# A change to a kernel

A Trainium2 kernel in raw Bass. Each change is traced through the code before it is run; then its result is given, and at the end why.

## The inputs

The reference program's inputs, by name, type and shape:

~~~text
x: float32 [1250, 1024]
src: int32 [41250]
dst: int32 [41250]
edge_weight: float32 [41250]
L0_gnn_bias: float32 [1024]
L0_mix_W_qkv: float32 [1024, 3072]
L0_mix_qn_w: float32 [1024]
L0_mix_kn_w: float32 [1024]
L0_mix_W_out: float32 [1024, 1024]
L0_mix_b_out: float32 [1024]
L0_ffn_norm_scale: float32 [1024]
L0_ffn_gate_w: float32 [1024, 8]
L0_ffn_gate_b: float32 [8]
L0_ffn_mlp1_w: float32 [8, 1024, 512]
L0_ffn_mlp1_b: float32 [8, 512]
L0_ffn_mlp2_w: float32 [8, 256, 1024]
L0_ffn_mlp2_b: float32 [8, 1024]
~~~

## The kernel

This version passes the check below. Parts that the changes do not touch are left out, as marked.

~~~python
from contextlib import ExitStack
import concourse.bass as bass
from concourse import mybir
F32 = mybir.dt.float32
F16 = mybir.dt.float16
I32 = mybir.dt.int32
U32 = mybir.dt.uint32
ALU = mybir.AluOpType
ACT = mybir.ActivationFunctionType
AX = mybir.AxisListType
ENG = mybir.EngineType
P = 128
N, D = 1250, 1024
TT = 125
NT = N // TT
KT = D // P
HEADS = 16
PAIRS = HEADS // 2
AT_UNITS = PAIRS * NT // 2
E, HID = 8, 256
BIAS = 2 * HID + D
NE = 41250
CHUNKS = -(-NE // P)
LAST_ROWS = CHUNKS - 2 * P
WIN = 16
WINDOWS = D // WIN
G = 8
KV_GROUPS, Q_GROUPS = 3 * NT, 3 * KT
GROUPS = KV_GROUPS + Q_GROUPS
STEPS = (GROUPS + 2) * G
assert GROUPS * G >= CHUNKS + WINDOWS - 1
GRP = [(0, 418), (418, 416), (834, 416)]
GW = 418
AW = 2 * TT
PIECE = 2048
N_PIECE_Q, N_PIECE_O, N_PIECE_1, N_PIECE_2 = 4, 4, 16, 8
PIECES = 32
BLOCKS = (2 * N + E * (P - 1)) // P
SLOTS = BLOCKS * P
SX = 32.0
SW = 256.0
ST = 16.0
EPS_LN, EPS_Q, EPS_T = 1e-5, 1e-6, 1e-5
XNT_AT = 0
A_AT = 40000
B_AT = A_AT + 65536
C_AT = B_AT + 32768
S_AT = C_AT + 32768
TOP = 212800
def build_gps_layer(nc, x, src, dst, edge_weight, gnn_bias, w_qkv, qn_w, kn_w, w_flat, b_out,
                    norm_scale, gate_w, gate_b, mlp1_b, mlp2_b, out):
    scratch = lambda name, shape, dt: nc.dram_tensor(name, shape, dt, kind="Internal").ap()
    split_dram = scratch("split_dram", [2, PIECES, P, PIECE], F16)
    wg_dram = scratch("wg_dram", [2, D * D], F16)
    t_dram = scratch("t_dram", [N, D], F32)
    base_dram = scratch("base_dram", [N, D], F32)
    y_dram = scratch("y_dram", [SLOTS, D], F32)
    with ExitStack() as ctx:
        arena = ctx.enter_context(nc.sbuf_tensor("arena", [P, TOP // 4], F32))
        bank = [ctx.enter_context(nc.psum_tensor(f"bank{b}", [P, 512], F32)) for b in range(8)]
        sem = lambda name: ctx.enter_context(nc.semaphore(name))
        def view(at, shape, dt=F32):
            size = 2 if dt == F16 else 4
            n = 1
            for s in shape:
                n *= s
            assert at % 4 == 0 and at + n * size <= TOP, (at, shape)
            v = arena[:, at // 4:at // 4 + -(-n * size // 4)]
            if dt != F32:
# ... lines 70 to 77 left out
            def __init__(self, at, end):
                self.at, self.end = at, end
            def __call__(self, shape, dt=F32):
                n = 2 if dt == F16 else 4
                for s in shape:
                    n *= s
                v = view(self.at, shape, dt)
                self.at += -(-n // 32) * 32
                assert self.at <= self.end, (self.at, self.end)
                return v
        S = Place(S_AT, TOP)
# ... lines 89 to 118 left out
        C = Place(C_AT, S_AT)
# ... lines 120 to 130 left out
        B = Place(B_AT, C_AT)
# ... lines 132 to 147 left out
        wo = view(B_AT, [2, KT, D], F16)
        acc_part = view(table_at, [2, WINDOWS // 8, 8 * P], F16)
        T = Place(table_at, TOP)
# ... lines 151 to 156 left out
        wg = view(C_AT, [2, KT, D], F16)
# ... lines 158 to 160 left out
        C = Place(C_AT, S_AT)
        bias = C([3 * BIAS])
        T = C
# ... lines 164 to 172 left out
        R = Place(24576, A_AT)
# ... lines 174 to 194 left out
        gate_w_ready = sem("gate_w_ready"); t_whole = sem("t_whole");
        kv_mm = sem("kv_mm"); k_sq = sem("k_sq"); kw_ready = sem("kw_ready"); k_hi = sem("k_hi")
        k_ss = sem("k_ss"); k_sd = sem("k_sd"); k_rs = sem("k_rs"); v_hi = sem("v_hi")
        v_lo = sem("v_lo"); kv_used = sem("kv_used")
        hot_ready = sem("hot_ready"); hot_key = sem("hot_key"); step_mm = sem("step_mm"); acc_done = sem("acc_done")
        dve_step = sem("dve_step"); act_step = sem("act_step"); pool_step = sem("pool_step")
        kvb_zero = sem("kvb_zero"); kvb_ready = sem("kvb_ready"); kvf_hi = sem("kvf_hi")
        wq_in = [sem(f"wq_in{h}") for h in range(2)]
        q_mm = sem("q_mm"); q_evac = sem("q_evac"); q_split = sem("q_split")
        eps_mm = sem("eps_mm"); eps_ready = sem("eps_ready")
        at_mm = sem("at_mm"); at_f = sem("at_f"); at_hi = sem("at_hi"); at_done = sem("at_done")
        acc_hi = sem("acc_hi"); acc_lo = sem("acc_lo")
        acc_out = sem("acc_out")
        wg_in = sem("wg_in"); wo_in = sem("wo_in"); mixc_in = sem("mixc_in"); mixc_ready = sem("mixc_ready")
        xm_in = [sem(f"xm_in{h}") for h in range(2)]
        xb_ready = sem("xb_ready"); mix_mm = sem("mix_mm"); x1_ready = sem("x1_ready"); x1_half = sem("x1_half")
        xn2_ready = sem("xn2_ready"); base_ready = sem("base_ready")
        base_out = [sem(f"base_out{h}") for h in range(2)]
        sd2_ready = sem("sd2_ready"); stat2_ready = sem("stat2_ready")
        t_ready = sem("t_ready")
        t_out = [sem(f"t_out{h}") for h in range(2)]
        tt_psum = sem("tt_psum"); tt_hi = sem("tt_hi"); tt_done = sem("tt_done")
        gate_mm = sem("gate_mm"); gate_done = sem("gate_done")
# ... lines 218 to 220 left out
        w_slot_in = sem("w_slot_in"); expert_ready = sem("expert_ready")
        row_in = [sem(f"row_in{h}") for h in range(2)]; idx_ready = sem("idx_ready")
        rt_psum = sem("rt_psum"); rt_hi = sem("rt_hi"); rt_done = sem("rt_done")
        h_mm = sem("h_mm"); h_evac = sem("h_evac"); glu_ready = sem("glu_ready"); sg_ready = sem("sg_ready")
# ... lines 225 to 230 left out
        START = 1
        class Steps:
            def __init__(self, eng, s):
                self.eng, self.s, self.base, self.n = eng, s, 0, 0
            def done(self, ins):
                self.n += 1
                ins.then_inc(self.s, 1)
                self.eng.wait_ge(self.s, self.base + self.n)
            def enter(self, i, per):
                self.start = self.base + self.n if not hasattr(self, "start") else self.start
                self.base, self.n, self.per = self.start + i * per, 0, per
            def leave(self, iters):
                assert self.n == self.per, (self.n, self.per)
                self.base, self.n = self.start + iters * self.per, 0
                del self.start
        def apart(eng):
            eng.sem_inc(passed, 1)
        def tok(i, n=TT):
            return bass.ds(i * TT, n)
# ... lines 250 to 254 left out
        def tile_dma(eng, to, frm, s):
            for a, b in ((0, 112), (112, TT)):
                eng.dma_start(to[a:b], frm[a:b]).then_inc(s, 16)
        def row_of(rows3, i):
            return rows3[bass.ds(i, 1)].rearrange("o p d -> (o p) d")
        block = ctx.enter_context(nc.Block())
        @block.sync
        def _(sp):
# ... lines 263 to 271 left out
            def load_x(i, h):
                sp.wait_ge(xn_ready, i - 1)
                tile_dma(sp, xs[h], row_of(x_rows, i), x_in[h])
            def load_wkv(m, h):
                if not (isinstance(m, int) and m < 2):
                    sp.wait_ge(part_lo, m - 1)
                sp.dma_start(stage[h], wkv_rows[bass.ds(m, 1), :, D:3 * D].rearrange("o p c -> (o p) c")).then_inc(stage_in[h], 16)
# ... lines 279 to 291 left out
            def ask(m, h):
                if isinstance(m, int) and m < 2:
                    sp.wait_ge(part_lo, KT - 1 + m)
                else:
                    sp.wait_ge(piece_done, m - 1)
                sp.dma_start(stage[h], w_flat[bass.ds(m, 1)].rearrange("o p c -> (o p) c")).then_inc(stage_in[h], 16)
            def store(m, h):
                sp.wait_ge(piece_done, m + 1)
                for hl in range(2):
                    sp.dma_start(split_dram[hl, bass.ds(m, 1)].rearrange("o p c -> (o p) c"), part[h][:, hl, :]).then_inc(part_out[h], 16)
            ask(0, 0)
            sp.wait_ge(xt_done, 2 + NT)
            sp.dma_start(knw, kn_w.partition_broadcast(P)).then_inc(knw_in, 16)
            ask(1, 1)
            with sp.Fori(0, N_PIECE_Q // 2 - 1) as t:
                for h in range(2):
                    store(2 * t + h, h)
                    ask(2 * t + h + 2, h)
            m0 = N_PIECE_Q - 2
            with sp.Fori(0, (PIECES - N_PIECE_Q) // 2 - KT // 2) as t:
                for h in range(2):
                    store(m0 + 2 * t + h, h)
                    ask(m0 + 2 * t + h + 2, h)
            m1 = m0 + (PIECES - N_PIECE_Q) - KT
            for h in range(2):
                sp.wait_ge(part_out[h], 32 * N_PIECE_Q // 2)
            def load_wq(t, h):
                for hl in range(2):
                    sp.dma_start(wq[h][:, hl, :, :], split_dram[hl, bass.ds(t, 1), :, h * D:(h + 1) * D].rearrange("o p (k c) -> (o p) k c", c=P)).then_inc(wq_in[h], 16)
            sp.wait_ge(kv_used, START + NT)
            for h in range(2):
                load_wq(0, h)
            with sp.Fori(0, KT // 2 - 1) as t:
                for h in range(2):
                    store(m1 + 2 * t + h, h)
                    ask(m1 + 2 * t + h + 2, h)
                for h in range(2):
                    sp.wait_ge(q_mm, 6 * t + 3 * h + 3)
                    load_wq(t + 1, h)
            for h in range(2):
                store(PIECES - 4 + h, h)
                ask(PIECES - 2 + h, h)
            for h in range(2):
                store(PIECES - 2 + h, h)
            for h in range(2):
                sp.wait_ge(part_out[h], 32 * PIECES // 2)
            sp.wait_ge(eps_mm, 3)
            for hl in range(2):
                for m in range(N_PIECE_O):
                    sp.dma_start(wo[:, hl, 2 * m:2 * m + 2, :], split_dram[hl, N_PIECE_Q + m].rearrange("p (k c) -> p k c", c=D)).then_inc(wo_in, 16)
            wg_win = wg_dram.rearrange("l (w m c) -> l m w c", m=P, c=P)
            for k in range(KT):
                sp.wait_ge(acc_lo, k + 1)
                for hl in range(2):
                    sp.dma_start(wg_win[hl, :, 8 * k:8 * k + 8, :], acc_part[:, hl, k, :].rearrange("p (w c) -> p w c", c=P)).then_inc(acc_out, 16)
            sp.wait_ge(acc_out, 16 * 2 * KT)
            for hl in range(2):
                sp.dma_start(wg[:, hl, :, :], wg_dram[hl].rearrange("(k p c) -> p k c", p=P, c=D)).then_inc(wg_in, 16)
            sp.dma_start(bias_b, gnn_bias.partition_broadcast(P)).then_inc(mixc_in, 16)
            sp.dma_start(tm[1], b_out.partition_broadcast(P)).then_inc(mixc_in, 16)
            sp.dma_start(scale_b, norm_scale.partition_broadcast(P)).then_inc(mixc_in, 16)
            sp.dma_start(gate_bias, gate_b.partition_broadcast(P)).then_inc(mixc_in, 16)
            sp.dma_start(gate_f, gate_w).then_inc(mixc_in, 16)
            def load_expert(e, s):
                w1, w2 = eslot[e % 3]
                for hl in range(2):
                    for m in range(2):
                        sp.dma_start(w1[:, hl, m * PIECE:(m + 1) * PIECE], split_dram[hl, N_PIECE_Q + N_PIECE_O + 2 * e + m]).then_inc(s, 16)
                    sp.dma_start(w2[:, hl, :], split_dram[hl, N_PIECE_Q + N_PIECE_O + N_PIECE_1 + e]).then_inc(s, 16)
            tile_dma(sp, xm[0], x_rows[0], xm_in[0])
            tile_dma(sp, xm[1], x_rows[1], xm_in[1])
            def store_mixed(i, h):
                sp.wait_ge(t_ready, i + 1)
                tile_dma(sp, row_of(t_rows, i), tm[h], t_out[h])
                sp.wait_ge(base_ready, i + 1)
                tile_dma(sp, row_of(base_rows, i), xm[h], base_out[h])
            with sp.Fori(0, NT // 2 - 1) as t:
                for h in range(2):
                    store_mixed(2 * t + h, h)
# ... lines 371 to 376 left out
            def load_bias(e, s):
                at = e % 3 * BIAS
                sp.dma_start(bias[:, at:at + 2 * HID], mlp1_b[e * 2 * HID:(e + 1) * 2 * HID].partition_broadcast(P)).then_inc(s, 16)
                sp.dma_start(bias[:, at + 2 * HID:at + BIAS], mlp2_b[e * D:(e + 1) * D].partition_broadcast(P)).then_inc(s, 16)
            sp.wait_ge(mix_mm, 2 * NT)
            load_bias(0, w_slot_in)
            sp.wait_ge(w_slot_in, 128)
            sp.sem_inc(expert_ready, 1)
            for h in range(2):
                sp.wait_ge(base_out[h], 16 * NT)
                sp.wait_ge(t_out[h], 16 * NT)
            sp.sem_inc(t_whole, 1)
            sp.wait_ge(gate_done, START + NT)
            for e in (1, 2):
                load_expert(e, w_slot_in)
                load_bias(e, w_slot_in)
                sp.wait_ge(w_slot_in, 128 * (e + 1))
                sp.sem_inc(expert_ready, 1)
            for i in range(NT):
                tile_dma(sp, cb[i], base_rows[i], c_base_in)
            sp.wait_ge(count_in, 1)
            for e in range(3, E):
                done = sp.value_load(base_i[0:1, e - 2:e - 1], min_val=1, max_val=BLOCKS)
# ... lines 400 to 410 left out
        def _(pool):
# ... lines 412 to 438 left out
            def piece_lo(t, h, a=0, b=PIECE):
                if a == 0:
                    pool.wait_ge(part_hi, KT + 2 * t + h + 1)
                ins = pool.tensor_tensor(part[h][:, 1, a:b], stage[h][:, a:b], part[h][:, 0, a:b], ALU.subtract)
                if b == PIECE:
                    ins.then_inc(piece_done, 1)
            for h in range(2):
                piece_lo(0, h)
            with pool.Fori(0, NT) as t:
                for h in range(2):
                    piece_lo(1 + t, h)
            pool.wait_ge(kv_used, START + NT)
            for t_ in kvb:
                pool.memset(t_, 0.0).then_inc(kvb_zero, 1)
            st.done(pool.memset(head_mask, 0.0))
            for a in (0, 64):
                pool.memset(head_mask[a:a + 64, a:a + 64], 1.0).then_inc(kvb_zero, 1)
            pool.wait_ge(kvb_zero, 4)
            st.done(pool.memset(qss, 0.0))
            for h in range(2):
                piece_lo(NT + 1, h)
            with pool.Fori(0, KT // 2) as t:
                for u in range(6):
                    h, g = divmod(u, 3)
# ... lines 463 to 475 left out
            def attend_lo(j, g, unit):
                pool.wait_ge(at_hi, unit + 1)
                pool.tensor_tensor(ut[:, 1, j, bass.ds(g * AW, AW)], att[j % 2], ut[:, 0, j, bass.ds(g * AW, AW)],
                                   ALU.subtract).then_inc(at_done, 1)
            for j in range(PAIRS):
                attend_lo(j, 0, j)
            pool.wait_ge(mixc_in, 80)
            pool.tensor_tensor(bias_b, bias_b, tm[1], ALU.add).then_inc(mixc_ready, 1)
            pool.wait_ge(mixc_ready, 1)
            def mix_in(i, h, t):
                pool.wait_ge(xm_in[h], 32 * (t + 1))
                pool.tensor_tensor(xm[h][0:TT], xm[h][0:TT], bias_b[0:TT], ALU.add).then_inc(xb_ready, 1)
            def mix_out(i, h):
                pool.wait_ge(xn2_ready, i + 1)
                pool.tensor_tensor(xm[h][0:TT], xm[h][0:TT], xn2[0:TT], ALU.add).then_inc(base_ready, 1)
# ... lines 491 to 510 left out
            def gather(b, s):
                pool.tensor_copy(row_idx[s], tok_of[:, bass.ds(b, 1)]).then_inc(idx_ready, 1)
                pool.wait_ge(idx_ready, b + 1)
                apart(pool)
                pool.indirect_dma_start(out=rows[s], out_offset=None, in_=t_dram,
                                        in_offset=bass.IndirectOffsetOnAxis(ap=row_idx[s], axis=0)).then_inc(row_in[s], 16)
            gather(0, 0)
            gather(1, 1)
# ... lines 519 to 535 left out
        def _(pe):
# ... lines 537 to 547 left out
            def table_column(c):
                for r in range(3):
                    n = rows_of[r]
                    lhs, rhs = (ones[0:n, :], win_pick) if c == 3 else ((key_c, lo_c, ew)[c][0:n, r, :], pick)
                    mm = pe.matmul(bank[4 + c][:, 0:STEPS], lhs, rhs[0:n, r, :], start=(r == 0), stop=(r == 2))
                mm.then_inc(table_mm, 1)
            def xt_tile(i, h):
                pe.wait_ge(xn_ready, i + 1)
                pe.wait_ge(xt_done, i + 1)
                for k in range(KT):
                    mm = pe.transpose(bank[2 * h + k // 4][:, (k % 4) * TT:(k % 4 + 1) * TT], xn[h][0:TT, k * P:(k + 1) * P], ident[0:TT, 0:TT])
                mm.then_inc(xt_psum, 1)
# ... lines 560 to 573 left out
            def kv_unit(i, b, c0):
                for k in range(KT):
                    for n, (l, r) in enumerate(((0, 0), (0, 1), (1, 0))):
                        mm = pe.matmul(bank[b][0:TT, :], xt[:, l, k, tok(i)], wkv[:, r, k, c0:c0 + 512],
                                       start=(k == 0 and n == 0), stop=(k == KT - 1 and n == 2))
                mm.then_inc(kv_mm, 1)
            def kv_sums():
                for p in range(PAIRS):
                    for l, r in ((0, 0), (0, 1), (1, 0)):
                        mm = pe.matmul(bank[3 + p // 3][:, (p % 3) * 130:(p % 3) * 130 + 129], kt_[l][0:TT, p * P:(p + 1) * P],
                                       vt_[r][0:TT, p, 0:129], start=False, stop=False, skip_group_check=True)
                mm.then_inc(kv_used, 1)
            def steps(n, h):
                pe.wait_ge(hot_ready, n + 1)
                pe.wait_ge(acc_done, START + G * n)
                for j in range(G):
                    o = bank[6 + j // 4][:, (j % 4) * P:(j % 4 + 1) * P]
                    pe.matmul(o, one_hot[h][:, 1, :, j], one_hot[h][:, 0, :, j], start=True, stop=False)
                    mm = pe.matmul(o, one_hot[h][:, 2, :, j], one_hot[h][:, 0, :, j], start=False, stop=True)
                    if j % 4 == 3:
                        mm.then_inc(step_mm, 1)
            def kv_tile(i, s, first=False):
                kv_unit(i, 0, 0)
                if not first:
                    pe.wait_ge(v_lo, 2 * i)
                    kv_sums()
                steps(3 * i, s % 2)
                kv_unit(i, 1, 512)
                kv_unit(i, 2, 1024)
                steps(3 * i + 1, (s + 1) % 2)
                pe.wait_ge(kw_ready, 2 * i + 2)
                kv_unit(i, 1, 1536)
                steps(3 * i + 2, (s + 2) % 2)
            kv_tile(0, 0, True)
            kv_tile(1, 3)
            with pe.Fori(1, NT // 2) as t:
                for h in range(2):
                    kv_tile(2 * t + h, 3 * h)
            pe.wait_ge(v_lo, 2 * NT)
            kv_sums()
            with pe.Fori(0, KT // 2) as t:
                for u in range(6):
                    h, g = divmod(u, 3)
                    a, n = GRP[g]
                    if g == 0:
                        pe.wait_ge(wq_in[h], 32 * (t + 1))
                    pe.wait_ge(q_evac, START + 6 * t + max(u - 2, 0))
                    for k in range(KT):
                        for c, (l, r) in enumerate(((0, 0), (1, 0), (0, 1))):
                            mm = pe.matmul(bank[u % 3][:, 0:n], wq[h][:, l, k, :], xt[:, r, k, a:a + n],
                                           start=(k == 0 and c == 0), stop=(k == KT - 1 and c == 2))
                    mm.then_inc(q_mm, 1)
                    steps(KV_GROUPS + 6 * t + u, u % 2)
            pe.wait_ge(q_split, START + 9 * KT)
            pe.wait_ge(q_evac, START + 3 * KT)
            pe.wait_ge(kvb_ready, 1)
            for g in range(3):
                pe.matmul(bank[g][:, 0:GRP[g][1]], ones, qss[:, g, 0:GRP[g][1]], start=True, stop=True).then_inc(eps_mm, 1)
            def attend_unit(j, g, unit):
                o = bank[2 + j % 2]
                pe.wait_ge(at_f, START + (max(unit - 1, 0) if isinstance(unit, int) else unit - 1))
                for at, w in ((0, kvb), (256, ksb)):
                    for c, (l, r) in enumerate(((0, 0), (1, 0), (0, 1))):
                        mm = pe.matmul(o[:, at:at + AW], w[l][:, j, :], ut[:, r, j, bass.ds(g * AW, AW)], start=(c == 0), stop=(c == 2))
                mm.then_inc(at_mm, 1)
            pe.wait_ge(eps_ready, 3)
            for j in range(PAIRS):
                attend_unit(j, 0, j)
            pe.wait_ge(wo_in, 16 * 2 * N_PIECE_O)
            def mix_tile(i, h, t, attend=True):
                if h == 0:
                    pe.wait_ge(at_done, START + PAIRS * (t + 1))
                for half in range(2):
                    c0 = half * 512
                    if not (isinstance(i, int) and i == 0):
                        pe.wait_ge(x1_half, 2 * i - 1 + half)
                    for m, (a_, w_) in enumerate(((ut, wo), (xt, wg))):
                        if m == 1 and isinstance(i, int) and i == 0 and half == 0:
                            pe.wait_ge(wg_in, 32)
                        for k in range(KT):
                            for c, (l, r) in enumerate(((0, 0), (0, 1), (1, 0))):
                                mm = pe.matmul(bank[half][0:TT, :], a_[:, l, k, tok(i)], w_[:, r, k, c0:c0 + 512],
                                               start=(m == 0 and k == 0 and c == 0), stop=(m == 1 and k == KT - 1 and c == 2))
                        if m == 1:
                            mm.then_inc(mix_mm, 1)
                        if attend:
                            j = 4 * h + 2 * half + m
                            attend_unit(j, t + 1, PAIRS * (t + 1) + j)
            def gate_tile(i, h):
                pe.wait_ge(t_ready, i + 1)
                for k in range(KT):
                    mm = pe.transpose(bank[4 + k // 4][:, (k % 4) * TT:(k % 4 + 1) * TT], tm[h][0:TT, k * P:(k + 1) * P], ident[0:TT, 0:TT])
                mm.then_inc(tt_psum, 1)
            def gate_logits(i):
                pe.wait_ge(tt_done, i + 1)
                pe.wait_ge(gate_done, START + i)
                for k in range(KT):
                    for c, (l, r) in enumerate(((0, 0), (0, 1), (1, 0))):
                        mm = pe.matmul(bank[6][0:TT, 0:E], tt[:, l, k, :], gate_hl[:, r, k * E:(k + 1) * E],
                                       start=(k == 0 and c == 0), stop=(k == KT - 1 and c == 2))
                mm.then_inc(gate_mm, 1)
            mix_tile(0, 0, 0)
            mix_tile(1, 1, 0)
            gate_tile(0, 0)
            pe.wait_ge(gate_w_ready, 1)
            with pe.Fori(1, NT // 2 - 1) as t:
                for h in range(2):
                    i = 2 * t + h
# ... lines 682 to 684 left out
            for h in range(2):
                i = NT - 2 + h
                mix_tile(i, h, NT // 2 - 1, attend=False)
                gate_logits(i - 2)
                gate_tile(i - 1, 1 - h)
# ... lines 690 to 699 left out
            def row_T(b, s, q):
                pe.wait_ge(row_in[s], 16 * (q + 1))
                for k in range(KT):
                    mm = pe.transpose(bank[2 + 2 * s + k // 4][:, (k % 4) * P:(k % 4 + 1) * P], rows[s][:, k * P:(k + 1) * P], ident)
                mm.then_inc(rt_psum, 1)
            def up(b, s, off, half):
                if half == 0:
                    pe.wait_ge(rt_done, b + 1)
                    pe.wait_ge(h_evac, b)
                for k in range(4 * half, 4 * half + 4):
                    for c, (l, r) in enumerate(((0, 0), (0, 1), (1, 0))):
                        mm = pe.matmul(bank[6][:, :], rowT[s][:, l, k, :], arena16[:, bass.ds(off + (r * KT + k) * 512, 512)],
                                       start=(k == 0 and c == 0), stop=(k == KT - 1 and c == 2))
                if half == 1:
                    mm.then_inc(h_mm, 1)
            def act_T(b):
                pe.wait_ge(act_ready, b + 1)
                for k in range(2):
                    mm = pe.transpose(bank[7][:, k * P:(k + 1) * P], act[:, k * P:(k + 1) * P], ident)
                mm.then_inc(at_psum, 1)
            def down(b):
                off = pe.value_load(blk_i[0:1, bass.ds(b, 1)], min_val=0, max_val=TOP // 2 - 12288)
                pe.wait_ge(a_done, b + 1)
                pe.wait_ge(y_ready, START + b)
                for half in range(2):
                    for k in range(2):
                        for c, (l, r) in enumerate(((0, 0), (0, 1), (1, 0))):
                            mm = pe.matmul(bank[half][:, :], actT[:, l, k, :], arena16[:, bass.ds(off + 8192 + r * 2048 + k * D + half * 512, 512)],
                                           start=(k == 0 and c == 0), stop=(k == 1 and c == 2))
                mm.then_inc(y_mm, 1)
            def expert_block(b, s, q, first=False, last=False):
                off = pe.value_load(blk_i[0:1, bass.ds(b, 1)], min_val=0, max_val=TOP // 2 - 12288)
                need = pe.value_load(exp_i[0:1, bass.ds(b, 1)], min_val=0, max_val=E)
                if not last:
                    row_T(b + 1, 1 - s, q + s)
                pe.wait_ge(expert_ready, need + 1)
                up(b, s, off, 0)
                if not first:
                    act_T(b - 1)
                up(b, s, off, 1)
                if not first:
                    down(b - 1)
# ... lines 742 to 752 left out
        def _(act_e):
# ... lines 754 to 758 left out
            def xt_copy(i, h):
                a_.wait_ge(xt_psum, i + 1)
                apart(a_)
                for b in range(2):
                    a_.activation(xt[:, 0, 4 * b:4 * b + 4, tok(i)], bank[2 * h + b][:, 0:4 * TT].rearrange("p (k n) -> p k n", n=TT), ACT.Copy).then_inc(xt_hi, 1)
            def ln_sqrt(i, h):
                a_.wait_ge(stat_ready, i + 1)
                a_.activation(ln_sd[0:TT, h, :], ln_mv[0:TT, h, 1:2], ACT.Sqrt, bias=eps_x[0:TT], scale=1.0 / (SX * SX)).then_inc(sd_ready, 1)
            def wkv_hi(m, h, t):
                a_.wait_ge(stage_in[h], 16 * (t + 1))
                apart(a_)
                a_.activation(wkv[:, 0, bass.ds(m, 1), :].rearrange("p o c -> p (o c)"), stage[h], ACT.Copy, scale=SW).then_inc(part_hi, 1)
# ... lines 771 to 779 left out
            def piece_hi(t, h):
                a_.wait_ge(stage_in[h], 16 * (KT // 2 + t + 1))
                a_.activation(stage[h], stage[h], ACT.Copy, scale=SW).then_inc(piece_scaled, 1)
                a_.wait_ge(piece_scaled, 2 * t + h + 1)
                if not (isinstance(t, int) and t == 0):
                    a_.wait_ge(part_out[h], 32 * t)
                a_.activation(part[h][:, 0, :], stage[h], ACT.Copy).then_inc(part_hi, 1)
            for h in range(2):
                piece_hi(0, h)
            def k_half(i, c):
                a_.wait_ge(kv_mm, 4 * i + c + 1)
                a_.activation(junk[0:TT], bank[c][0:TT, :], ACT.Square, accum_out=tiny[0:TT, c:c + 1]).then_inc(k_sq, 1)
                a_.wait_ge(kw_ready, 2 * i + c + 1)
                a_.activation(kt_[0][0:TT, c * 512:(c + 1) * 512], kw[0:TT], ACT.Relu).then_inc(k_hi, 1)
            def v_half(i, c):
                a_.wait_ge(kv_mm, 4 * i + 3 + c)
                a_.activation(vt_[0][0:TT, 4 * c:4 * c + 4, 0:P], bank[2 - c][0:TT, :].rearrange("p (a b) -> p a b", b=P),
                              ACT.Copy, scale=tiny[0:TT, 4:5]).then_inc(v_hi, 1)
            def kv_tile(i, t, h):
                k_half(i, 0)
                piece_hi(1 + 2 * t + h, 0)
                k_half(i, 1)
                a_.wait_ge(k_ss, i + 1)
                a_.activation(tiny[0:TT, 3:4], tiny[0:TT, 2:3], ACT.Sqrt, bias=eps_k[0:TT], scale=2.0 ** -20).then_inc(k_sd, 1)
                a_.wait_ge(k_rs, i + 1)
                v_half(i, 0)
                piece_hi(1 + 2 * t + h, 1)
                v_half(i, 1)
            with a_.Fori(0, NT // 2) as t:
                for h in range(2):
                    kv_tile(2 * t + h, t, h)
            a_.wait_ge(kv_used, START + NT)
            a_.wait_ge(kvb_zero, 4)
            for p in range(PAIRS):
# ... lines 814 to 820 left out
            with a_.Fori(0, KT // 2) as t:
                for u in range(6):
# ... lines 823 to 828 left out
                    if u % 3 == 0:
                        piece_hi(12 + t, u // 3)
            a_.wait_ge(hot_ready, GROUPS + 2)
            for g in range(3):
                a_.wait_ge(eps_mm, g + 1)
# ... lines 834 to 837 left out
            def attend_hi(j, g, unit):
                a_.wait_ge(at_f, START + unit + 1)
                apart(a_)
                a_.activation(ut[:, 0, j, bass.ds(g * AW, AW)], att[j % 2], ACT.Copy).then_inc(at_hi, 1)
            def mix_sqrt(i, h):
                a_.wait_ge(stat2_ready, 2 * i + 1)
                a_.activation(ln_sd[0:TT, h, :], ln_mv[0:TT, h, 1:2], ACT.Sqrt, bias=eps_b[0:TT]).then_inc(sd2_ready, 1)
                a_.wait_ge(stat2_ready, 2 * i + 2)
                a_.activation(tiny[0:TT, 1:2], tiny[0:TT, 0:1], ACT.Sqrt, bias=eps_t[0:TT], scale=1.0 / (ST * ST)).then_inc(sd2_ready, 1)
            def tt_copy(i):
                a_.wait_ge(tt_psum, i + 1)
                a_.wait_ge(gate_mm, START + i)
                for b in range(2):
                    a_.activation(tt[:, 0, 4 * b:4 * b + 4, :], bank[4 + b][:, 0:4 * TT].rearrange("p (k n) -> p k n", n=TT), ACT.Copy).then_inc(tt_hi, 1)
            def mix_period(i, h, t, attend=True, first=False):
                if attend:
                    for j in range(4 * h, 4 * h + 4):
                        attend_hi(j, t + 1, PAIRS * (t + 1) + j)
                if not first:
                    tt_copy(i - 1)
                mix_sqrt(i, h)
# ... lines 859 to 870 left out
            def row_hi(b, s, first=False):
                a_.wait_ge(rt_psum, b + 1)
                if not first:
                    a_.wait_ge(h_mm, b - 1)
                for q in range(2):
                    a_.activation(rowT[s][:, 0, 4 * q:4 * q + 4, :], bank[2 + 2 * s + q][:, :].rearrange("p (k n) -> p k n", n=P), ACT.Copy).then_inc(rt_hi, 1)
            def act_hi(b):
                a_.wait_ge(at_psum, b + 1)
                a_.wait_ge(y_mm, b)
                a_.activation(actT[:, 0, :, :], bank[7][:, 0:2 * P].rearrange("p (k n) -> p k n", n=P), ACT.Copy).then_inc(a_hi, 1)
            def sigmoid(b):
                a_.wait_ge(glu_ready, b + 1)
                a_.wait_ge(act_ready, b)
                a_.activation(sg, glu, ACT.Sigmoid, scale=1.702).then_inc(sg_ready, 1)
            def store_y(b, s):
                a_.wait_ge(y_ready, START + b + 1)
                a_.dma_start(y_dram[bass.ds(b * P, P), :], ysb[s]).then_inc(y_out[s], 16)
# ... lines 888 to 907 left out
        def _(v):
# ... lines 909 to 938 left out
            def read_table():
                v.wait_ge(table_mm, 5)
                st.done(v.tensor_copy(win_f, bank[7][:, 0:STEPS]))
                v.scalar_tensor_tensor(key16, win_f, -float(P), bank[4][:, 0:STEPS], ALU.mult, ALU.add)
                v.tensor_copy(lo16, bank[5][:, 0:STEPS])
                st.done(v.tensor_scalar(wsc, bank[6][:, 0:STEPS], SW, None, ALU.mult))
                st.done(v.tensor_copy(whi, wsc))
                v.tensor_tensor(wlo, wsc, whi, ALU.subtract)
                v.tensor_scalar(win_at, win_f, float(P), None, ALU.mult).then_inc(table_done, 1)
                v.wait_ge(table_done, 1)
            def stats(i, h, t):
                v.wait_ge(x_in[h], 32 * (t + 1))
                v.bn_stats(ln_st[0:TT, h, 0:6], xs[h][0:TT, 0:512])
                st.done(v.bn_stats(ln_st[0:TT, h, 6:12], xs[h][0:TT, 512:1024]))
                apart(v)
                v.bn_aggr(ln_mv[0:TT, h, :], ln_st[0:TT, h, :]).then_inc(stat_ready, 1)
            def norm(i, h):
                v.wait_ge(sd_ready, i + 1)
                st.done(v.reciprocal(ln_rs[0:TT, h, :], ln_sd[0:TT, h, :]))
                v.tensor_scalar(xn[h][0:TT], xs[h][0:TT], ln_mv[0:TT, h, 0:1], ln_rs[0:TT, h, :], ALU.subtract, ALU.mult).then_inc(xn_ready, 1)
            def xt_lo(i, h):
                for b in range(2):
                    v.wait_ge(xt_hi, 2 * i + b + 1)
                    ins = v.tensor_tensor(xt[:, 1, 4 * b:4 * b + 4, tok(i)], bank[2 * h + b][:, 0:4 * TT].rearrange("p (k n) -> p k n", n=TT),
                                          xt[:, 0, 4 * b:4 * b + 4, tok(i)], ALU.subtract)
                ins.then_inc(xt_done, 1)
            def wkv_lo(m, h):
                v.wait_ge(part_hi, m + 1)
                v.scalar_tensor_tensor(wkv[:, 1, bass.ds(m, 1), :].rearrange("p o c -> p (o c)"), stage[h], SW,
                                       wkv[:, 0, bass.ds(m, 1), :].rearrange("p o c -> p (o c)"), ALU.mult, ALU.subtract).then_inc(part_lo, 1)
# ... lines 969 to 985 left out
            def make(n, s, k):
                cols = lambda a: a[:, bass.ds(n * G, G)].unsqueeze(1).to_broadcast([P, P, G])
                if k == 0:
                    v.tensor_tensor(one_hot[s][:, 0], col_iota, cols(lo16), ALU.is_equal)
                elif k == 1:
                    v.wait_ge(hot_ready, n)
                    v.tensor_tensor(key_hot, col_iota, cols(key16), ALU.is_equal).then_inc(hot_key, 1)
                elif k == 2:
                    v.wait_ge(hot_key, n + 1)
                    v.tensor_tensor(one_hot[s][:, 1], key_hot, cols(whi), ALU.mult)
                else:
                    v.tensor_tensor(one_hot[s][:, 2], key_hot, cols(wlo), ALU.mult).then_inc(hot_ready, 1)
            def accumulate(n, s):
                _, at = nc.values_load_multi_w_load_instructions(
                    win_at[0:1, bass.ds(n * G, G)], engines=(ENG.DVE,), min_val=0, max_val=(WINDOWS - 1) * P,
                    skip_runtime_bounds_check_because="the table clips windows to WINDOWS - 1")
                for j in range(G):
                    v.wait_ge(step_mm, 2 * n + j // 4 + 1)
                    v.wait_ge(acc_done, START + G * n + j)
                    v.tensor_tensor(w_acc[:, bass.ds(at[j], P)], bank[6 + j // 4][:, (j % 4) * P:(j % 4 + 1) * P],
                                    w_acc[:, bass.ds(at[j], P)], ALU.add).then_inc(acc_done, 1)
                    if j >= 4:
                        make(n + 2, s, j - 4)
# ... lines 1009 to 1011 left out
            def k_half(i, c):
                v.wait_ge(k_sq, 2 * i + c + 1)
                v.scalar_tensor_tensor(kw[0:TT], bank[c][0:TT, :], 1.0 / SW, knw[0:TT, c * 512:(c + 1) * 512], ALU.mult, ALU.mult).then_inc(kw_ready, 1)
                v.wait_ge(k_hi, 2 * i + c + 1)
                st.done(v.scalar_tensor_tensor(kt_[1][0:TT, c * 512:(c + 1) * 512], kw[0:TT], 0.0, kt_[0][0:TT, c * 512:(c + 1) * 512], ALU.max, ALU.subtract))
            def v_half(i, c):
                v.wait_ge(v_hi, 2 * i + c + 1)
                v.scalar_tensor_tensor(vt_[1][0:TT, 4 * c:4 * c + 4, 0:P], bank[2 - c][0:TT, :].rearrange("p (a b) -> p a b", b=P),
                                       tiny[0:TT, 4:5], vt_[0][0:TT, 4 * c:4 * c + 4, 0:P], ALU.mult, ALU.subtract).then_inc(v_lo, 1)
            def kv_tile(i, s):
                v.wait_ge(kv_used, START + i)
                k_half(i, 0)
                accumulate(3 * i, s % 2)
                k_half(i, 1)
                v.tensor_tensor(tiny[0:TT, 2:3], tiny[0:TT, 0:1], tiny[0:TT, 1:2], ALU.add).then_inc(k_ss, 1)
                v.wait_ge(k_sd, i + 1)
                st.done(v.reciprocal(tiny[0:TT, 4:5], tiny[0:TT, 3:4]))
                st.done(v.tensor_scalar(tiny[0:TT, 5:6], tiny[0:TT, 4:5], SX * SW, None, ALU.mult))
                st.done(v.tensor_scalar(vt_[0][0:TT, :, P], ones[0:TT, 0:PAIRS], tiny[0:TT, 5:6], None, ALU.mult))
                v.scalar_tensor_tensor(vt_[1][0:TT, :, P], ones[0:TT, 0:PAIRS], tiny[0:TT, 5:6], vt_[0][0:TT, :, P], ALU.mult, ALU.subtract).then_inc(k_rs, 1)
                v_half(i, 0)
                accumulate(3 * i + 1, (s + 1) % 2)
                v_half(i, 1)
                accumulate(3 * i + 2, (s + 2) % 2)
            v.wait_ge(acc_zero, 1)
            v.wait_ge(knw_in, 16)
            with v.Fori(0, NT // 2) as t:
                st.enter(t, 10)
                for h in range(2):
                    kv_tile(2 * t + h, 3 * h)
            st.leave(NT // 2)
            v.wait_ge(kvf_hi, 1)
            for p in range(PAIRS):
                for r0 in (0, 64):
                    c0 = (p % 3) * 130 + r0
                    v.scalar_tensor_tensor(kvb[1][r0:r0 + 64, p, r0:r0 + 64], bank[3 + p // 3][r0:r0 + 64, c0:c0 + 64], 2.0 ** -12,
                                           kvb[0][r0:r0 + 64, p, r0:r0 + 64], ALU.mult, ALU.subtract)
            for b in range(3):
                n = min(3, PAIRS - 3 * b)
                ins = v.tensor_scalar(ksf[:, 3 * b:3 * b + n], bank[3 + b][:, 0:390].rearrange("p (a b) -> p a b", b=130)[:, 0:n, P], 2.0 ** -12, None, ALU.mult)
            st.done(ins)
            for p in range(PAIRS):
                ins = v.tensor_scalar(ksb[0][:, p, :], head_mask, ksf[:, p:p + 1], None, ALU.mult)
            st.done(ins)
            for p in range(PAIRS):
                ins = v.scalar_tensor_tensor(ksb[1][:, p, :], head_mask, ksf[:, p:p + 1], ksb[0][:, p, :], ALU.mult, ALU.subtract)
            ins.then_inc(kvb_ready, 1)
            with v.Fori(0, KT // 2) as t:
                for u in range(6):
                    accumulate(KV_GROUPS + 6 * t + u, u % 2)
            for k in range(8):
                v.wait_ge(acc_hi, k + 1)
                v.tensor_tensor(acc_part[:, 1, k, :], w_acc[:, k * D:(k + 1) * D], acc_part[:, 0, k, :], ALU.subtract).then_inc(acc_lo, 1)
            def attend_unit(j, g, unit):
                o, a = bank[2 + j % 2], att[j % 2]
                v.wait_ge(at_mm, unit + 1)
                v.wait_ge(at_done, START + (max(unit - 1, 0) if isinstance(unit, int) else unit - 1))
                st.done(v.tensor_tensor(a, o[:, 256:256 + AW], eps_row[:, bass.ds(g * AW, AW)], ALU.add))
                st.done(v.reciprocal(a, a))
                v.scalar_tensor_tensor(a, o[:, 0:AW], SX, a, ALU.mult, ALU.mult).then_inc(at_f, 1)
            v.wait_ge(eps_ready, 3)
            for j in range(PAIRS):
                attend_unit(j, 0, j)
            v.wait_ge(mixc_in, 80)
            st.done(v.tensor_scalar(gate_hl[:, 0, :], gate_f, SW, None, ALU.mult))
            v.scalar_tensor_tensor(gate_hl[:, 1, :], gate_f, SW, gate_hl[:, 0, :], ALU.mult, ALU.subtract).then_inc(gate_w_ready, 1)
            def add_half(i, h, half):
                c = slice(half * 512, half * 512 + 512)
                v.wait_ge(xb_ready, i + 1)
                v.wait_ge(mix_mm, 2 * i + half + 1)
                v.scalar_tensor_tensor(xm[h][0:TT, c], bank[half][0:TT, :], 1.0 / (SX * SW), xm[h][0:TT, c], ALU.mult, ALU.add).then_inc(x1_half, 1)
            def mix_norm(i, t, h):
                v.wait_ge(x1_half, 2 * i + 2)
# ... lines 1085 to 1098 left out
            def tt_lo(i):
                for b in range(2):
                    v.wait_ge(tt_hi, 2 * i + b + 1)
                    ins = v.tensor_tensor(tt[:, 1, 4 * b:4 * b + 4, :], bank[4 + b][:, 0:4 * TT].rearrange("p (k n) -> p k n", n=TT),
                                          tt[:, 0, 4 * b:4 * b + 4, :], ALU.subtract)
                ins.then_inc(tt_done, 1)
            def gate(i):
                v.wait_ge(gate_mm, START + i + 1)
                v.scalar_tensor_tensor(logits[0:TT, bass.ds(i, 1), :].rearrange("p a b -> p (a b)"), bank[6][0:TT, 0:E], 1.0 / (ST * SW), gate_bias[0:TT],
                                       ALU.mult, ALU.add).then_inc(gate_done, 1)
            def mix_period(i, t, h, attend=True):
                for half in range(2):
                    for j in (4 * h + 2 * half, 4 * h + 2 * half + 1):
                        if j % 2 == 1:
                            add_half(i, h, half)
                        if attend:
                            attend_unit(j, t + 1, PAIRS * (t + 1) + j)
                if not isinstance(i, int) or i >= 2:
                    gate(i - 2)
                if not isinstance(i, int) or i >= 1:
                    tt_lo(i - 1)
                mix_norm(i, t, h)
            mix_period(0, 0, 0)
            mix_period(1, 0, 1)
            with v.Fori(1, NT // 2 - 1) as t:
                st.enter(t - 1, 22)
                for h in range(2):
                    mix_period(2 * t + h, t, h)
            st.leave(NT // 2 - 2)
            for h in range(2):
                mix_period(NT - 2 + h, NT // 2 - 1, h, attend=False)
            gate(NT - 2)
            tt_lo(NT - 1)
# ... lines 1132 to 1194 left out
            def row_lo(b, s):
                for q in range(2):
                    v.wait_ge(rt_hi, 2 * b + q + 1)
                    ins = v.tensor_tensor(rowT[s][:, 1, 4 * q:4 * q + 4, :], bank[2 + 2 * s + q][:, :].rearrange("p (k n) -> p k n", n=P),
                                          rowT[s][:, 0, 4 * q:4 * q + 4, :], ALU.subtract)
                ins.then_inc(rt_done, 1)
            def swiglu(b):
                at = v.value_load(bias_i[0:1, bass.ds(b, 1)], min_val=0, max_val=2 * BIAS)
                v.wait_ge(h_mm, b + 1)
                v.scalar_tensor_tensor(hb, bank[6][:, :], 1.0 / (ST * SW), bias[:, bass.ds(at, 2 * HID)], ALU.mult, ALU.add).then_inc(h_evac, 1)
                v.wait_ge(h_evac, b + 1)
                pairs = hb.rearrange("p (j c) -> p j c", c=2)
                v.tensor_scalar(glu, pairs[:, :, 0], 7.0, None, ALU.min).then_inc(glu_ready, 1)
                st.done(v.tensor_scalar(lin, pairs[:, :, 1], -7.0, 7.0, ALU.max, ALU.min))
                st.done(v.scalar_tensor_tensor(lin, lin, 1.0, glu, ALU.add, ALU.mult))
                v.wait_ge(sg_ready, b + 1)
                v.wait_ge(at_psum, b)
                v.scalar_tensor_tensor(act, lin, SX, sg, ALU.mult, ALU.mult).then_inc(act_ready, 1)
            def act_lo(b):
                v.wait_ge(a_hi, b + 1)
                v.tensor_tensor(actT[:, 1, :, :], bank[7][:, 0:2 * P].rearrange("p (k n) -> p k n", n=P), actT[:, 0, :, :], ALU.subtract).then_inc(a_done, 1)
            def evac_y(b, s, q):
                at = v.value_load(bias_i[0:1, bass.ds(b, 1)], min_val=0, max_val=2 * BIAS)
                v.wait_ge(y_mm, b + 1)
                v.wait_ge(y_out[s], START + 16 * q)
                for half in range(2):
                    ins = v.scalar_tensor_tensor(ysb[s][:, half * 512:half * 512 + 512], bank[half][:, :], 1.0 / (SX * SW),
                                                 bias[:, bass.ds(at + 2 * HID + half * 512, 512)], ALU.mult, ALU.add)
                ins.then_inc(y_ready, 1)
# ... lines 1224 to 1249 left out
_OUT = (N, D)
def kernel(**inputs):
# ... lines 1252 to 1258 left out
    wo = a["L0_mix_W_out"].reshape(N_PIECE_O, 2, P, D).transpose(0, 2, 1, 3).reshape(N_PIECE_O, P, PIECE)
# ... lines 1260 to 1271 left out
    args = {k: nc.dram_tensor(f"in_{k}", v.shape, mybir.dt.from_np(v.dtype), kind="ExternalInput").ap() for k, v in arrays.items()}
    out = nc.dram_tensor("out_x", _OUT, F32, kind="ExternalOutput").ap()
# ... lines 1274 to 1277 left out
~~~

## The check

Each version is built for the chip and then run in the instruction-level simulator with its race detector on. The run must end, and the outputs must be finite and agree with the reference within bounds. A version can fail by a data race, a semaphore race, a deadlock, NaN or inf, wrong values, a read of memory that it has not written, or a refusal by the build. The simulator fills memory that was never written with NaN and refuses most reads of bytes that still belong to an earlier tile. The race detector takes semaphore waits and drains, with what follows from them, as order. Queue order serves between TensorE's matmuls and transposes, except in the row-tile case below; on another engine it does not order a compute instruction's write after an earlier compute instruction's read, whatever the distance. It also counts as data races, when nothing orders them, two engines on one PSUM bank and 32-partition quadrant, reads included; two matmuls from different row tiles of one tiling mode into one bank and quadrant; and two Pool instructions in which different Q7 cores both read or both write the same 16 partitions, the cores being counted from each operand's start partition. A wait on an engine's compute instruction covers its earlier compute instructions. Most reads of SBUF or PSUM bytes last written under another tensor's name are refused, padding included.

## Change 1, to the kernel above

~~~diff
--- before.py
+++ after.py
@@ -25,10 +25,10 @@
 WIN = 16
 WINDOWS = D // WIN
 G = 8
-KV_GROUPS, Q_GROUPS = 3 * NT, 3 * KT
-GROUPS = KV_GROUPS + Q_GROUPS
+KV_GROUPS = 3 * NT
+GROUPS = -(-(CHUNKS + WINDOWS - 1) // G)
 STEPS = (GROUPS + 2) * G
-assert GROUPS * G >= CHUNKS + WINDOWS - 1
+assert GROUPS == KV_GROUPS + 3 * (KT - 2) + 1
 GRP = [(0, 418), (418, 416), (834, 416)]
 GW = 418
 AW = 2 * TT
@@ -318,7 +318,7 @@
             def load_wq(t, h):
                 for hl in range(2):
                     sp.dma_start(wq[h][:, hl, :, :], split_dram[hl, bass.ds(t, 1), :, h * D:(h + 1) * D].rearrange("o p (k c) -> (o p) k c", c=P)).then_inc(wq_in[h], 16)
-            sp.wait_ge(kv_used, START + NT)
+            sp.wait_ge(kv_mm, 4 * NT)
             for h in range(2):
                 load_wq(0, h)
             with sp.Fori(0, KT // 2 - 1) as t:
@@ -335,18 +335,25 @@
                 store(PIECES - 2 + h, h)
             for h in range(2):
                 sp.wait_ge(part_out[h], 32 * PIECES // 2)
+            def load_wo(half):
+                for hl in range(2):
+                    for m in range(N_PIECE_O):
+                        sp.dma_start(wo[:, hl, 2 * m:2 * m + 2, half * 512:half * 512 + 512],
+                                     split_dram[hl, N_PIECE_Q + m].rearrange("p (k c) -> p k c", c=D)[:, :, half * 512:half * 512 + 512]).then_inc(wo_in, 16)
             sp.wait_ge(eps_mm, 3)
-            for hl in range(2):
-                for m in range(N_PIECE_O):
-                    sp.dma_start(wo[:, hl, 2 * m:2 * m + 2, :], split_dram[hl, N_PIECE_Q + m].rearrange("p (k c) -> p k c", c=D)).then_inc(wo_in, 16)
+            load_wo(0)
             wg_win = wg_dram.rearrange("l (w m c) -> l m w c", m=P, c=P)
             for k in range(KT):
                 sp.wait_ge(acc_lo, k + 1)
                 for hl in range(2):
                     sp.dma_start(wg_win[hl, :, 8 * k:8 * k + 8, :], acc_part[:, hl, k, :].rearrange("p (w c) -> p w c", c=P)).then_inc(acc_out, 16)
             sp.wait_ge(acc_out, 16 * 2 * KT)
-            for hl in range(2):
-                sp.dma_start(wg[:, hl, :, :], wg_dram[hl].rearrange("(k p c) -> p k c", p=P, c=D)).then_inc(wg_in, 16)
+            for half in range(2):
+                for hl in range(2):
+                    sp.dma_start(wg[:, hl, :, half * 512:half * 512 + 512],
+                                 wg_dram[hl].rearrange("(k p c) -> p k c", p=P, c=D)[:, :, half * 512:half * 512 + 512]).then_inc(wg_in, 16)
+                if half == 0:
+                    load_wo(1)
             sp.dma_start(bias_b, gnn_bias.partition_broadcast(P)).then_inc(mixc_in, 16)
             sp.dma_start(tm[1], b_out.partition_broadcast(P)).then_inc(mixc_in, 16)
             sp.dma_start(scale_b, norm_scale.partition_broadcast(P)).then_inc(mixc_in, 16)
@@ -387,6 +394,7 @@
                 sp.wait_ge(t_out[h], 16 * NT)
             sp.sem_inc(t_whole, 1)
             sp.wait_ge(gate_done, START + NT)
+            sp.wait_ge(row_in[1], 16)
             for e in (1, 2):
                 load_expert(e, w_slot_in)
                 load_bias(e, w_slot_in)
@@ -447,9 +455,10 @@
             with pool.Fori(0, NT) as t:
                 for h in range(2):
                     piece_lo(1 + t, h)
-            pool.wait_ge(kv_used, START + NT)
+            pool.wait_ge(kv_mm, 4 * NT)
             for t_ in kvb:
                 pool.memset(t_, 0.0).then_inc(kvb_zero, 1)
+            pool.wait_ge(kv_used, START + NT)
             st.done(pool.memset(head_mask, 0.0))
             for a in (0, 64):
                 pool.memset(head_mask[a:a + 64, a:a + 64], 1.0).then_inc(kvb_zero, 1)
@@ -611,7 +620,7 @@
                     kv_tile(2 * t + h, 3 * h)
             pe.wait_ge(v_lo, 2 * NT)
             kv_sums()
-            with pe.Fori(0, KT // 2) as t:
+            def q_units(t, groups):
                 for u in range(6):
                     h, g = divmod(u, 3)
                     a, n = GRP[g]
@@ -623,7 +632,11 @@
                             mm = pe.matmul(bank[u % 3][:, 0:n], wq[h][:, l, k, :], xt[:, r, k, a:a + n],
                                            start=(k == 0 and c == 0), stop=(k == KT - 1 and c == 2))
                     mm.then_inc(q_mm, 1)
-                    steps(KV_GROUPS + 6 * t + u, u % 2)
+                    if u < groups:
+                        steps(KV_GROUPS + 6 * t + u, u % 2)
+            with pe.Fori(0, KT // 2 - 1) as t:
+                q_units(t, 6)
+            q_units(KT // 2 - 1, 1)
             pe.wait_ge(q_split, START + 9 * KT)
             pe.wait_ge(q_evac, START + 3 * KT)
             pe.wait_ge(kvb_ready, 1)
@@ -639,7 +652,6 @@
             pe.wait_ge(eps_ready, 3)
             for j in range(PAIRS):
                 attend_unit(j, 0, j)
-            pe.wait_ge(wo_in, 16 * 2 * N_PIECE_O)
             def mix_tile(i, h, t, attend=True):
                 if h == 0:
                     pe.wait_ge(at_done, START + PAIRS * (t + 1))
@@ -648,17 +660,17 @@
                     if not (isinstance(i, int) and i == 0):
                         pe.wait_ge(x1_half, 2 * i - 1 + half)
                     for m, (a_, w_) in enumerate(((ut, wo), (xt, wg))):
-                        if m == 1 and isinstance(i, int) and i == 0 and half == 0:
-                            pe.wait_ge(wg_in, 32)
+                        if isinstance(i, int) and i == 0:
+                            pe.wait_ge((wo_in, wg_in)[m], ((16 * 2 * N_PIECE_O, 32)[m]) * (half + 1))
+                        if attend:
+                            j = 4 * h + 2 * half + m
+                            attend_unit(j, t + 1, PAIRS * (t + 1) + j)
                         for k in range(KT):
                             for c, (l, r) in enumerate(((0, 0), (0, 1), (1, 0))):
                                 mm = pe.matmul(bank[half][0:TT, :], a_[:, l, k, tok(i)], w_[:, r, k, c0:c0 + 512],
                                                start=(m == 0 and k == 0 and c == 0), stop=(m == 1 and k == KT - 1 and c == 2))
                         if m == 1:
                             mm.then_inc(mix_mm, 1)
-                        if attend:
-                            j = 4 * h + 2 * half + m
-                            attend_unit(j, t + 1, PAIRS * (t + 1) + j)
             def gate_tile(i, h):
                 pe.wait_ge(t_ready, i + 1)
                 for k in range(KT):
@@ -1056,9 +1068,10 @@
             for p in range(PAIRS):
                 ins = v.scalar_tensor_tensor(ksb[1][:, p, :], head_mask, ksf[:, p:p + 1], ksb[0][:, p, :], ALU.mult, ALU.subtract)
             ins.then_inc(kvb_ready, 1)
-            with v.Fori(0, KT // 2) as t:
+            with v.Fori(0, KT // 2 - 1) as t:
                 for u in range(6):
                     accumulate(KV_GROUPS + 6 * t + u, u % 2)
+            accumulate(GROUPS - 1, 0)
             for k in range(8):
                 v.wait_ge(acc_hi, k + 1)
                 v.tensor_tensor(acc_part[:, 1, k, :], w_acc[:, k * D:(k + 1) * D], acc_part[:, 0, k, :], ALU.subtract).then_inc(acc_lo, 1)
@@ -1108,11 +1121,10 @@
                                        ALU.mult, ALU.add).then_inc(gate_done, 1)
             def mix_period(i, t, h, attend=True):
                 for half in range(2):
-                    for j in (4 * h + 2 * half, 4 * h + 2 * half + 1):
-                        if j % 2 == 1:
-                            add_half(i, h, half)
-                        if attend:
+                    if attend:
+                        for j in (4 * h + 2 * half, 4 * h + 2 * half + 1):
                             attend_unit(j, t + 1, PAIRS * (t + 1) + j)
+                    add_half(i, h, half)
                 if not isinstance(i, int) or i >= 2:
                     gate(i - 2)
                 if not isinstance(i, int) or i >= 1:
~~~

### Trace

1. Hunks in order.
- Constants: `Q_GROUPS` goes, `GROUPS` is computed, and `STEPS` follows.
- SP: the first `load_wq` waits `kv_mm` instead of `kv_used`.
- SP: `load_wo(half)` cuts the `wo` load into column halves on `wo_in`. The `wg` load is cut likewise on `wg_in`, with `load_wo(1)` between its halves.
- SP: `row_in[1]` is awaited before experts 1 and 2.
- Pool: the `kvb` memsets wait `kv_mm`, while `head_mask` still waits `kv_used`.
- PE: `q_units(t, groups)` runs three looped trips with 6 groups and one with 1 group (banks 0-2, 6, 7).
- PE `mix_tile`: waits on `wo_in` and `wg_in` per half, and `attend_unit` ahead of the mix matmuls (banks 0-3).
- DVE: three looped trips plus `accumulate(GROUPS - 1, 0)`. In `mix_period`, both attends come before `add_half`.

2. Group counts. CHUNKS = ceil(41250/128) = 323, and 323 + 63 = 386, so GROUPS = 49 and STEPS = 408. The assertion gives 30 + 18 + 1 = 49. PE runs groups 0..29 in the KV part, 30..47 in three q trips, and 48 at `q_units(3, 1)` with u = 0. DVE accumulates the same 49. Group 48 uses slot 0 on both engines. `make(n + 2, ...)` reaches group 50, columns 400..407, inside 408. `hot_ready` ends at 51, which is what `a_.wait_ge(hot_ready, GROUPS + 2)` asks. For group 48 DVE waits `step_mm` 97 and 98, and PE supplies 2 × 49 = 98. The counts close.

3. Could `acc_part` overwrite one-hots still being read by PE? The 51st `hot_ready` is at j = 7 of the last `accumulate`, after `v.wait_ge(step_mm, ...)` at 98. By then the matmuls of group 48 are complete, and groups 49 and 50 have no reader. The lines that issue `acc_hi` are left out. The printed `hot_ready` wait stands ahead of them and covers earlier DVE instructions.

4. `kv_mm` at `4 * NT` = 40. `kv_tile` calls `kv_unit` four times with one increment each, over 10 tiles, so 40 is the final value. It covers every read of `wkv` by PE, but not the last `kv_sums`, which reads `kt_` and `vt_`. Whether `wq` and `kvb` lie over `wkv` only is decided in the left-out placements, and no fault is printed. ACT still waits both `kv_used` and `kvb_zero` at 4 before writing `kvb`. The four increments remain two from `kvb` and two from `head_mask`.

5. The wait on `row_in[1]` at 16. `gather(1, 1)` posts it. Printed lines feed the gather from `row_idx` and `t_dram`, neither of which needs experts 1 or 2. A later gather into slot 1 reuses rows that `row_T(1)` must read first, and that read has its own `row_in` wait. The intervening Pool lines are left out. No cycle appears in print.

6. Mix order, checked for deadlock. At tile 0 half 0, PE issues attend unit 8, mix m = 0, attend unit 9, then mix m = 1 with `mix_mm` 1. DVE takes units 8 and 9, then `add_half` at `mix_mm` 1. Unit 9 on PE needs `at_f` >= START + 8, which units 0..7 satisfy. For tile 1 half 0, `x1_half` >= 1 is the add of tile 0 half 0, which DVE issues before unit 12. In a middle tile i = 4, half 1, PE waits `x1_half` 8, the add of tile 3 half 1, and DVE reaches that before the unit PE issues next. In the last two tiles `attend=False` leaves only the adds. Bank 2 or 3 is rewritten by unit u after `at_f` START + u - 1, which covers unit u - 2. This part closes.

7. The shapes of the split loads. Each `wo` DMA moves [128, 2, 512] on both sides, and `wg` moves [128, 8, 512], partitions in dim 0 and a contiguous last dim. Both halves cover columns 0..1023. `wo_in` gets 2 × 4 × 16 = 128 per half, 256 in all, and `wg_in` gets 32 per half, 64 in all. The totals match PE's waits of 128/256 and 32/64, so nothing hangs.

8. Does `wo_in` >= 128 mean that half 0 has landed? PE executes `pe.wait_ge((wo_in, wg_in)[m], ...)` with 128 at half 0. Between `load_wo(0)` and `load_wo(1)` SP waits `acc_lo` and `acc_out` at 256, then issues two `wg` DMAs. None of these waits is on `wo_in`. Neither `acc_out` nor `acc_lo` implies that the eight `wo` DMAs finished: they are separate DMAs and other engines' work. Nor does SP wait for PE to pass its 128. So sixteen DMAs may be in flight on `wo_in`.

9. Could queue order rescue this? The Trainium skill's DMA page says completion is not FIFO per issuing engine, and that two in-flight DMAs sharing a semaphore let a wait pass on the later one's increments while the earlier has not landed. Concretely, seven DMAs of half 0 give 112, and increments from one DMA of `load_wo(1)` can supply the other 16. PE then reads `wo[:, r, k, 0:512]` with one piece missing. That is a wait which different increments can meet.

10. The same question for `wg_in`, where the gap is smaller. Half 0 issues two DMAs (32), `load_wo(1)` issues eight without waiting, and half 1 issues two more on `wg_in`. PE's wait at 32 can be met by one DMA of each half. No SP wait on `wg_in` separates them. In the version before, `wo_in` was awaited only at 128 and `wg_in` only at 32, the full totals, so every increment had to be in. `load_expert` also shares a semaphore, but SP waits `w_slot_in` at 128 × (e + 1) before issuing the next set. The new loads have no such line.

11. Weighing. Groups, PSUM reuse and the mix order close in print. The layout behind the earlier `kv_mm` waits is unseen and does not carry the verdict. The intermediate waits at `wo_in` 128 and `wg_in` 32 lack order against the second half's increments, whatever the timing of a particular run. PE meets the `wo_in` one first, at the start of `mix_tile(0, 0, 0)`. A stale read of `wo` would be its consequence, so the forecast is a report of a semaphore race there.

Verdict before the run: it fails with a semaphore race (chance of passing: 6 in 100).

### Result

The version failed with a semaphore race.

~~~text
SemaphoreRace: PE (I-2875) waits for semaphore $163 wg_in >= 32, which can be met by SP (I-352) (incremented it to 16), SP (I-353) (incremented it to 32) and also by SP (I-362) (incremented it to 48), SP (I-363) (incremented it to 64): on hardware the wait may pass after either.
~~~

## Trying a fix

Step 10 found it: `wg_in` >= 32 counts half 0's I-352 and I-353, but half 1's I-362 and I-363 can supply increments too. Step 9's `wo_in` slip is mended alike. SP must await each half 0 total before posting half 1.

~~~diff
--- before.py
+++ after.py
@@ -354,5 +354,7 @@
                                  wg_dram[hl].rearrange("(k p c) -> p k c", p=P, c=D)[:, :, half * 512:half * 512 + 512]).then_inc(wg_in, 16)
                 if half == 0:
+                    sp.wait_ge(wo_in, 16 * 2 * N_PIECE_O)
                     load_wo(1)
+                    sp.wait_ge(wg_in, 32)
             sp.dma_start(bias_b, gnn_bias.partition_broadcast(P)).then_inc(mixc_in, 16)
             sp.dma_start(tm[1], b_out.partition_broadcast(P)).then_inc(mixc_in, 16)
~~~

Half 1's increments on both semaphores become ordered after all that PE's waits at 128 and 32 count, and the totals stay 256 and 64. SP waits only for its own earlier DMAs, so no cycle arises, and no semaphore or space is added. The remaining risk is a second fault behind the first: the unseen layout under the earlier `kv_mm` waits, or the `row_in[1]` wait. That risk is moderate. Chance of passing: 83 in 100.

The patched version passed the check.

The pass confirms that both added waits together clear the report. It does not test either wait alone, nor a chip. The message reports only `wg_in`, so the try's "Step 9's `wo_in` slip" is not shown by a run, and the added `wo_in` wait may not be needed. The patch cures the fault and keeps both splits. It gives up an overlap: SP holds `wg` half 1 and the `mixc_in` loads until half 0 of `wg` is in. The cause's "SP must await" is too strong: one semaphore per half would do too.

## Why change 1 failed

The rule that decides is in the message, "the wait may pass after either", and in the Trainium skill's DMA page: two DMAs in flight on one semaphore can fill each other's count. An increment that a wait did not count is safe when it is ordered after the wait or after the increments counted. Before the change each wait asked for the semaphore's whole total. By that page a chip could be harmed too, through stale weights.

The trace in hindsight. Step 10 decided it and describes the reported pair. Step 11 is false where it says "the forecast is a report of a semaphore race there", at the `wo_in` wait. That wait does stand earlier in PE's program, but the message names `wg_in`. The two waits differ in what stands between the halves. Before `load_wo(1)` SP waits for the whole `acc_out` total, of DMAs that it issued after `load_wo(0)`. These span 128 partitions, so they use all 16 engines, and by the same page each engine's increment lands only after that engine's earlier writes. By that rule step 8 is false where it says that `acc_out` does not imply that the eight `wo` DMAs finished, and so is what steps 9 and 11 build on it for `wo_in`. The run does not settle how the check orders `wo_in`; its message does not mention it. Between the halves of `wg` no wait stands at all. Recounted and correct: 49 groups, STEPS 408, `step_mm` 98, `kv_mm` 40, `x1_half` 8. Step 4 rested on left-out placements, and steps 3 and 5 partly on left-out lines. The patched version's pass clears those for the check only.

To carry over. When a DMA load is split into parts that are awaited separately, check whether a later part can be issued on the same semaphore before the earlier part's wait is passed or its counted increments are known to be in. If it can, an intermediate count does not show which part has landed.
